# A change to a kernel

A Trainium2 kernel in Tile for eight cores. Each change is traced through the code before it is run; then its result is given, and at the end why.

## The inputs

From the reference program:

~~~python
kernel_name = 'mk_adaln_ffn_d1_seqx_r8_eb8bde'
~~~

The reference program's inputs, by name, type and shape, before any split over the cores:

~~~text
x: bfloat16 [128, 32, 256]
cond_2048: bfloat16 [128, 256]
L0_cond_W_ih: bfloat16 [256, 768]
L0_cond_W_hh: bfloat16 [256, 768]
L0_cond_b_ih: bfloat16 [768]
L0_cond_b_hh: bfloat16 [768]
L0_ffn_w_gate_up: bfloat16 [2048, 256]
L0_ffn_w_proj: bfloat16 [256, 1024]
~~~

## The kernel

This version passes the check below.

~~~python
import concourse.bass as bass
import concourse.tile as tile
from concourse import mybir
F32 = mybir.dt.float32
BF = mybir.dt.bfloat16
ACTF = mybir.ActivationFunctionType
ALU = mybir.AluOpType
ET = mybir.EngineType
B, T, D, H = 16, 32, 256, 1024
EPS = 1.1920928955078125e-07
CORES = ("core_a", "core_b", "hbm")
def input_shard_spec():
    return {
        "x": (CORES, None, None),
        "cond_2048": (CORES, None),
        "L0_ffn_w_gate_up": (CORES, None),
        "L0_ffn_w_proj": (None, CORES),
    }
def kernel(tc, ins, outs):
    nc = tc.nc
    x, cond = ins["x"], ins["cond_2048"]
    w_ih, w_hh = ins["L0_cond_W_ih"], ins["L0_cond_W_hh"]
    b_ih, b_hh = ins["L0_cond_b_ih"], ins["L0_cond_b_hh"]
    w_gu, w_pj = ins["L0_ffn_w_gate_up"], ins["L0_ffn_w_proj"]
    out = outs[0]
    group = [list(range(8))]
    with (
        tc.sbuf_pool(name="const", bufs=1) as cp,
        tc.sbuf_pool(name="work", bufs=4) as wp,
        tc.psum_pool(name="ring", bufs=1) as rp,
        tc.psum_pool(name="psum", bufs=4) as pp,
    ):
        ident = cp.tile([128, 128], BF, name="ident")
        xt = [cp.tile([128, 256], BF, name=f"xt{c}") for c in range(4)]
        wih_rn = cp.tile([128, 2, 2, 256], BF, name="wih_rn")
        wih_z = cp.tile([128, 2, 256], BF, name="wih_z")
        whh_rn = cp.tile([128, 2, 2, 256], BF, name="whh_rn")
        whh_z = cp.tile([128, 2, 256], BF, name="whh_z")
        whv = cp.tile([128, 2, 2, 256], BF, name="whv")
        ct = cp.tile([B, 256], BF, name="ct")
        bias = cp.tile([12, 128], BF, name="bias")
        wn = cp.tile([128, 12, 64], BF, name="wn")
        x2 = cp.tile([128, 2, T * B], BF, name="x2")
        x4 = cp.tile([128, 2, T * B], BF, name="x4")
        hT = cp.tile([128, 2, T * B], BF, name="hT")
        h0 = cp.tile([128, 2, B], BF, name="h0")
        H0 = cp.tile([128, 2, B], BF, name="H0")
        wsend = cp.tile([128, 768], BF, name="wsend")
        every = cp.tile([128, 8, 768], BF, name="every")
        selz = cp.tile([12, 6], BF, name="selz")
        sel4 = cp.tile([12, 6], BF, name="sel4")
        selRZ = cp.tile([12, 2, 2, B], BF, name="selRZ")
        selN = cp.tile([12, 2, B, 2], BF, name="selN")
        tRZ = cp.tile([128, 2, 2, B], F32, name="tRZ")
        tN = cp.tile([128, 2, B, 2], F32, name="tN")
        tr = [cp.tile([128, 2, B, 2], F32, name=f"tr{i}") for i in range(2)]
        ones = cp.tile([128, 1], BF, name="ones")
        mhalf = cp.tile([128, 1], F32, name="mhalf")
        warm = cp.tile([128, 8], F32, name="warm")
        pieces = [(4 * i, 4, 4) for i in range(7)] + [(28, 2, 8), (30, 1, 8), (31, 1, 4)]
        groups = [(0, 8), (8, 8), (16, 8), (24, 6), (30, 2)]
        recv = [cp.tile([128, n, 256], BF, name=f"recv{i}") for i, (_, n) in enumerate(groups)]
        xtail = {}
        Rb = rp.tile([128, 16, 2, B], F32, name="Rb")
        Zb = rp.tile([128, 16, 2, B], F32, name="Zb")
        Nb = [rp.tile([128, 8, 2, B, 2], F32, name=f"Nb{i}") for i in range(2)]
        def xsrc(t0, n):
            return x[:, t0 : t0 + n, :].rearrange("b t d -> t b d")
        def wsrc(w, g):
            return w[:, g * 256 : g * 256 + 256].rearrange("(k p) n -> p k n", p=128)
        nc.gpsimd.dma_start(out=bias[0:6, :], in_=b_ih[:].rearrange("(m p) -> m p", p=128))
        nc.gpsimd.dma_start(out=bias[6:12, :], in_=b_hh[:].rearrange("(m p) -> m p", p=128))
        nc.gpsimd.dma_start(out=ct[:], in_=cond[:, :])
        nc.sync.dma_start(out=wih_rn[:, :, 0, :], in_=wsrc(w_ih, 0))
        nc.scalar.dma_start(out=xt[0][:], in_=xsrc(0, 8))
        nc.sync.dma_start(out=wih_rn[:, :, 1, :], in_=wsrc(w_ih, 2))
        nc.scalar.dma_start(out=whh_rn[:, :, 0, :], in_=wsrc(w_hh, 0))
        nc.sync.dma_start(out=whh_rn[:, :, 1, :], in_=wsrc(w_hh, 2))
        nc.scalar.dma_start(out=wih_z[:], in_=wsrc(w_ih, 1))
        nc.sync.dma_start(out=whh_z[:], in_=wsrc(w_hh, 1))
        nc.sync.dma_start(
            out=wn[:, 0:8, :].rearrange("p (a g) e -> p a (g e)", a=2),
            in_=w_gu[:, :].rearrange("(a p) d -> p a d", p=128),
        )
        nc.sync.dma_start(
            out=wn[:, 8:12, :].rearrange("p (a g) e -> p a (g e)", a=2),
            in_=w_pj[:, :].rearrange("(a p) h -> p a h", p=128),
        )
        for c in range(1, 4):
            nc.sync.dma_start(out=xt[c][:], in_=xsrc(8 * c, 8))
        for i, (t0, n) in enumerate(groups):
            if n == 8:
                xtail[i] = xt[t0 // 8]
            else:
                xtail[i] = cp.tile([n * B, 256], BF, name=f"xtail{i}")
                nc.sync.dma_start(out=xtail[i][:], in_=xsrc(t0, n))
        nc.gpsimd.memset(ident[:], 0.0)
        nc.gpsimd.affine_select(
            out=ident[:], in_=ident[:], compare_op=ALU.not_equal, fill=1.0,
            base=0, pattern=[[-1, 128]], channel_multiplier=1,
        )
        nc.vector.memset(warm[:], 0.0)
        nc.scalar.activation(out=warm[:], in_=warm[:], func=ACTF.Silu)
        nc.vector.memset(ones[:], 1.0 / H)
        nc.vector.memset(mhalf[:], -0.5)
        for i in range(2):
            nc.vector.memset(tr[i][:], 0.0)
        nc.gpsimd.memset(selz[:], 0.0)
        nc.gpsimd.affine_select(
            out=selz[:], in_=selz[:], compare_op=ALU.not_equal, fill=2.0,
            base=-6, pattern=[[-1, 6]], channel_multiplier=1,
        )
        nc.gpsimd.affine_select(
            out=sel4[:], in_=selz[:], compare_op=ALU.not_equal, fill=4.0,
            base=0, pattern=[[-1, 6]], channel_multiplier=1,
        )
        nc.vector.tensor_copy(
            out=selN[:, :, :, 0], in_=selz[:, 4:6].unsqueeze(2).to_broadcast([12, 2, B])
        )
        nc.vector.tensor_copy(
            out=selN[:, :, :, 1], in_=sel4[:, 4:6].unsqueeze(2).to_broadcast([12, 2, B])
        )
        nc.gpsimd.affine_select(
            out=sel4[:], in_=selz[:], compare_op=ALU.not_equal, fill=2.0,
            base=0, pattern=[[-1, 6]], channel_multiplier=1,
        )
        nc.vector.tensor_copy(
            out=selRZ[:].rearrange("p g m b -> p (g m) b"), in_=sel4[:, 0:4].unsqueeze(2).to_broadcast([12, 4, B])
        )
        with (
            tc.collective(
                replica_groups=group,
                shared_outs=[every[:]] + [r[:] for r in recv],
                sems=1 + len(groups),
            ) as cc,
            tc.manual_schedule(engines={ET.PE, ET.Activation, ET.DVE, ET.Pool}),
        ):
            def mm(o, lhsT, rhs, start=False):
                nc.tensor.matmul(o, lhsT=lhsT, rhs=rhs, start=start, stop=False, skip_group_check=True)
            pe_q, gi_q, act_q, dve_q, pool_q = [], [], [], [], []
            def x_transpose(c):
                p = pp.tile([128, 2, 128], BF, name="g")
                for k in range(2):
                    nc.tensor.transpose(p[:, k, :], xt[c][:, k * 128 : (k + 1) * 128], ident[:])
                return p
            def gi(g, t0, n, par=None):
                ts = slice(t0 * B, (t0 + n) * B)
                items = []
                for m in range(2):
                    for k in range(2):
                        def one(m=m, k=k):
                            ms = slice(m * 128, m * 128 + 128)
                            if g == 2:
                                src = x4[:, k, ts].rearrange("p (t s b) -> p t s b", s=2, b=B)[:, :, par, :]
                                q = (t0 % 16) // 2
                                mm(Nb[par][:, q : q + n // 2, m, :, 1], wih_rn[:, k, 1, ms], src)
                            else:
                                src = x2[:, k, ts].rearrange("p (t b) -> p t b", b=B)
                                dst, w = (Rb, wih_rn[:, k, 0, ms]) if g == 0 else (Zb, wih_z[:, k, ms])
                                mm(dst[:, t0 % 16 : t0 % 16 + n, m, :], w, src)
                        items.append((max(32, n * B // (2 if g == 2 else 1)), one))
                return items
            def refill(g, t0, n, par=None):
                q = t0 % 16
                if g == 2:
                    o = Nb[par][:, q // 2 : (q + n) // 2].rearrange("p t m b s -> p t (m b s)")
                    i = tN[:].rearrange("p m b s -> p (m b s)").unsqueeze(1).to_broadcast([128, n // 2, 64])
                else:
                    o = (Rb if g == 0 else Zb)[:, q : q + n].rearrange("p t m b -> p t (m b)")
                    i = tRZ[:, 0 if g == 0 else 1].rearrange("p m b -> p (m b)").unsqueeze(1).to_broadcast([128, n, 32])
                nc.scalar.copy(o, i)
            def hr(t, w, v):
                for m in range(2):
                    for k in range(2):
                        mm(Rb[:, t % 16, m, :], w[:, k, 0, m * 128 : m * 128 + 128], v[:, k, :])
            def hn(t, w, v):
                for m in range(2):
                    for k in range(2):
                        mm(Nb[t % 2][:, (t % 16) // 2, m, :, :], w[:, k, 1, m * 128 : m * 128 + 128],
                           v[:, k, :].unsqueeze(2).to_broadcast([128, B, 2]))
            def hz(t, v):
                for m in range(2):
                    for k in range(2):
                        mm(Zb[:, t % 16, m, :], whh_z[:, k, m * 128 : m * 128 + 128], v[:, k, :])
            hm = [cp.tile([128, 8, n * B], BF, name=f"hm{i}") for i, (_, n) in enumerate(groups)]
            sq = [cp.tile([128, 8, n * B], BF, name=f"sq{i}") for i, (_, n) in enumerate(groups)]
            todo = [8 * n for _, n in groups]
            live = [0]
            def unit(i, j0):
                t0, n, nj = pieces[i]
                nt = n * B
                gr = [q for q, (g0, gn) in enumerate(groups) if g0 <= t0 < g0 + gn][0]
                off = (t0 - groups[gr][0]) * B
                st = {}
                def pe(a):
                    if a == 0:
                        st["g"] = pp.tile([128, 2, nj, nt], F32, name="g")
                    j = j0 + a
                    for s in range(2):
                        for k in range(2):
                            o = k * 256 + (j % 2) * 128
                            mm(st["g"][:, s, a, :], every[:, 4 * s + j // 2, o : o + 128], hT[:, k, t0 * B : t0 * B + nt],
                               start=a == 0 and s == 0 and k == 0)
                    if a == nj - 1:
                        act_q.append((60 + nj * nt * 0.84, b))
                def b():
                    sl = wp.tile([128, nj, nt], BF, name="sl")
                    nc.scalar.activation(out=sl[:], in_=st["g"][:, 0], func=ACTF.Silu, scale=0.5)
                    hj = hm[gr][:, j0 : j0 + nj, off : off + nt]
                    def c():
                        nc.vector.tensor_mul(hj, sl[:], st["g"][:, 1])
                        live[0] -= 1
                    def d():
                        nc.vector.tensor_mul(sq[gr][:, j0 : j0 + nj, off : off + nt], hj, hj)
                        todo[gr] -= nj * n
                        if todo[gr] == 0:
                            pe_q[0:0] = [(288, lambda j=j: proj(gr, j), j == 0) for j in range(8)]
                    dve_q.append((70 + nj * nt * 1.04, c))
                    dve_q.append((70 + nj * nt * 0.52, d))
                return [(4 * max(32, nt), lambda a=a: pe(a), a == 0) for a in range(nj)]
            po = {}
            def proj(i, j):
                t0, n = groups[i]
                nt = n * B
                if j == 0:
                    po[i] = pp.tile([128, 257], F32, name="g")
                    for jj in range(8):
                        mm(po[i][:nt, 256:257], sq[i][:, jj, :], ones[:], start=jj == 0)
                p = po[i]
                mm(p[:nt, 0:256], hm[i][:, j, :], every[:, j, 512:768])
                if j == 0:
                    ms = wp.tile([128, 1], F32, name="ms")
                    inv = wp.tile([128, 1], F32, name="inv")
                    ot = wp.tile([128, 256], BF, name="ot")
                    st = {"f": f"{i}"}
                    def e():
                        nc.vector.tensor_scalar_add(ms[:nt], p[:nt, 256:257], 4 * EPS)
                        pool_q.append(lambda: nc.gpsimd.tensor_tensor(
                            out=inv[:nt], in0=ms[:nt], in1=mhalf[:nt], op=ALU.pow))
                    po[i, "v"] = (inv, ot)
                    dve_q.insert(0, (75, e))
                if j == 7:
                    inv, ot = po[i, "v"]
                    def f(h):
                        cs = slice(128 * h, 128 * h + 128)
                        nc.vector.scalar_tensor_tensor(out=ot[:nt, cs], in0=p[:nt, cs], scalar=inv[:nt],
                                                       in1=xtail[i][:nt, cs], op0=ALU.mult, op1=ALU.add)
                        if h:
                            live[0] -= 1
                            pool_q.append(lambda: send(i, ot))
                    dve_q.append((260, lambda: f(0)))
                    dve_q.append((260, lambda: f(1)))
            def send(i, ot):
                t0, n = groups[i]
                nt = n * B
                cc.remote_dma_broadcast_einops(recv[i][:], ot[:nt], remote_sem=cc.sems[1 + i],
                                               repeat="R (t b) f -> S (R b) t f", sizes={"t": n, "b": B})
                cc.wait_inc(cc.sems[1 + i], 16, acquire=[recv[i][:]])
                nc.sync.dma_start(out=out[:, t0 : t0 + n, :], in_=recv[i][:])
            def run_pe(budget):
                while pe_q and budget > 0:
                    cost, f, need = pe_q[0]
                    if need and live[0] >= 4:
                        break
                    pe_q.pop(0)
                    live[0] += need
                    f()
                    budget -= cost
            def flush(q, budget=None):
                while q:
                    if budget is not None:
                        if q[0][0] > budget:
                            break
                        budget -= q[0][0]
                        q.pop(0)[1]()
                    else:
                        q.pop(0)()
            asum = cp.tile([128, 12], F32, name="asum")
            sc = cp.tile([128, 12], BF, name="scl")
            hf = cp.tile([128, 2, 12], F32, name="hf")
            m1 = cp.tile([128, 12, 64], BF, name="m1")
            m2 = cp.tile([128, 12, 64], BF, name="m2")
            wq = cp.tile([128, 12, 64], BF, name="wq")
            qdone = []
            def quant_items():
                qs = [slice(4 * i, 4 * i + 4) for i in range(3)]
                def bc(v, q):
                    return v[:, q].unsqueeze(2).to_broadcast([128, 4, 64])
                def red(q):
                    nc.vector.tensor_reduce(out=asum[:, q], in_=wn[:, q], axis=mybir.AxisListType.X, op=ALU.add,
                                            apply_absolute_value=True)
                def scales():
                    nc.vector.tensor_scalar(out=sc[:], in0=asum[:], scalar1=1.0 / 64, scalar2=1e-8, op0=ALU.mult, op1=ALU.max)
                    nc.vector.tensor_scalar_mul(hf[:, 0], sc[:], 0.5)
                    nc.vector.tensor_scalar_mul(hf[:, 1], sc[:], -0.5)
                def cmp1(q):
                    nc.vector.tensor_tensor(out=m1[:, q], in0=wn[:, q], in1=bc(hf[:, 0], q), op=ALU.is_gt)
                def cmp2(q):
                    nc.vector.tensor_tensor(out=m2[:, q], in0=wn[:, q], in1=bc(hf[:, 1], q), op=ALU.is_lt)
                    def pl():
                        nc.gpsimd.tensor_tensor(out=m1[:, q], in0=m1[:, q], in1=m2[:, q], op=ALU.subtract)
                        nc.gpsimd.tensor_tensor(out=wq[:, q], in0=m1[:, q], in1=bc(sc, q), op=ALU.mult)
                        qdone.append(q)
                    pool_q.append(pl)
                its = [(330, lambda q=q: red(q)) for q in qs] + [(200, scales)]
                for q in qs:
                    its += [(330, lambda q=q: cmp1(q)), (330, lambda q=q: cmp2(q))]
                return its
            def quant_transpose():
                p = pp.tile([128, 768], BF, name="g")
                w = wq[:].rearrange("p g e -> p (g e)")
                for k in range(2):
                    for a in range(2):
                        nc.tensor.transpose(p[:, k * 256 + a * 128 : k * 256 + a * 128 + 128],
                                            w[:, a * 256 + k * 128 : a * 256 + k * 128 + 128], ident[:])
                for a in range(2):
                    nc.tensor.transpose(p[:, 512 + a * 128 : 640 + a * 128], w[:, 512 + a * 128 : 640 + a * 128], ident[:])
                act_q.insert(0, (380, lambda: (nc.scalar.copy(wsend[:, 384:768], p[:, 384:768]), pool_q.append(wgather))))
                act_q.insert(0, (380, lambda: nc.scalar.copy(wsend[:, 0:384], p[:, 0:384])))
            def wgather():
                cc.remote_dma_broadcast_einops(every[:], wsend[:], remote_sem=cc.sems[0], repeat="R p f -> S p R f")
                cc.wait_inc(cc.sems[0], 16, acquire=[every[:]])
            def open_bank(dst, n, s, w):
                mm(dst, bias[:], s.unsqueeze(1).to_broadcast([12, n, w]), start=True)
            sN = selN[:].rearrange("p m b s -> p (m b s)")
            open_bank(Rb[:].rearrange("p t m b -> p t (m b)"), 16, selRZ[:, 0].rearrange("p m b -> p (m b)"), 32)
            open_bank(Nb[0][:].rearrange("p t m b s -> p t (m b s)"), 8, sN, 64)
            p0 = x_transpose(0)
            nc.vector.tensor_scalar_mul(x2[:, :, 0:32], p0[:, :, 0:32], 2.0)
            nc.vector.tensor_scalar_mul(x4[:, :, 0:32], p0[:, :, 0:32], 4.0)
            pc = pp.tile([128, 2, B], BF, name="g")
            for k in range(2):
                nc.tensor.transpose(pc[:, k, :], ct[:, k * 128 : (k + 1) * 128], ident[:B, :B])
            nc.vector.tensor_scalar_mul(H0[:], pc[:], 2.0)
            nc.vector.tensor_copy(h0[:], pc[:])
            nc.vector.tensor_scalar_mul(x2[:, :, 32:128], p0[:, :, 32:128], 2.0)
            nc.vector.tensor_scalar_mul(x4[:, :, 32:128], p0[:, :, 32:128], 4.0)
            for _, f in gi(0, 0, 2) + gi(2, 0, 2, 0):
                f()
            nc.gpsimd.tensor_scalar_mul(whv[:], whh_rn[:], 0.5)
            dve_q.extend(quant_items())
            wt, queued = None, set()
            fill, refills = [], []
            h_prev = h0[:]
            u = v = None
            ob = None
            for t in range(T):
                Rt, Nt, Zt = Rb[:, t % 16], Nb[t % 2][:, (t % 16) // 2], Zb[:, t % 16]
                trt = tr[t % 2]
                if t == 0:
                    hr(0, whh_rn, H0)
                    hn(0, whh_rn, H0)
                    open_bank(Zb[:].rearrange("p t m b -> p t (m b)"), 16, selRZ[:, 1].rearrange("p m b -> p (m b)"), 32)
                    for _, f in gi(1, 0, 2):
                        f()
                    hz(0, H0)
                else:
                    hr(t, whh_rn, u)
                    hn(t, whh_rn, u)
                    hz(t, Hs)
                nc.scalar.activation(out=trt[:, :, :, 1], in_=Rt, func=ACTF.Tanh, scale=0.25)
                if t:
                    flush(dve_q, 480)
                nc.vector.tensor_tensor_scan(
                    out=Nt.rearrange("p m b s -> p (m b s)"), data0=trt[:].rearrange("p m b s -> p (m b s)"),
                    data1=Nt.rearrange("p m b s -> p (m b s)"), initial=0.0, op0=ALU.mult, op1=ALU.add)
                tz = wp.tile([128, 2, B], F32, name="tz")
                nc.scalar.activation(out=tz[:], in_=Zt, func=ACTF.Tanh, scale=0.25)
                if refills:
                    a = refills.pop(0)
                    refill(*a)
                    gi_q.extend(gi(*a))
                v = wp.tile([128, 2, B], BF, name="v")
                nc.vector.scalar_tensor_tensor(out=v[:], in0=tz[:], scalar=1.0, in1=h_prev, op0=ALU.add, op1=ALU.mult)
                if t:
                    flush(dve_q, 210)
                nc.scalar.activation(out=Nt[:, :, :, 1], in_=Nt[:, :, :, 1], func=ACTF.Tanh, scale=0.25)
                u = wp.tile([128, 2, B], BF, name="u")
                nc.vector.scalar_tensor_tensor(out=u[:], in0=tz[:], scalar=1.0, in1=Nt[:, :, :, 1], op0=ALU.subtract,
                                               op1=ALU.mult, reverse0=True)
                Hs = hT[:, :, t * B : (t + 1) * B]
                nc.vector.scalar_tensor_tensor(out=Hs, in0=v[:], scalar=1.0 if t == 0 else 0.5, in1=u[:],
                                               op0=ALU.mult, op1=ALU.add)
                if t == 0:
                    open_bank(Nb[1][:].rearrange("p t m b s -> p t (m b s)"), 8, sN, 64)
                    for _, f in gi(2, 0, 2, 1) + gi(0, 2, 6) + gi(1, 2, 6) + gi(2, 2, 6, 1):
                        f()
                    fill.append((2, 2, 6, 0))
                    pt = pp.tile([128, 128], F32, name="g")
                    mm(pt[:, 0:64], bias[:], selN[:].rearrange("p m b s -> p (m b s)"), start=True)
                    mm(pt[:, 64:128], bias[:], selRZ[:].rearrange("p g m b -> p (g m b)"))
                    act_q.append((160, lambda: nc.scalar.copy(tN[:].rearrange("p m b s -> p (m b s)"), pt[:, 0:64])))
                    act_q.append((160, lambda: nc.scalar.copy(tRZ[:].rearrange("p g m b -> p (g m b)"), pt[:, 64:128])))
                if 1 <= t <= 3:
                    p = x_transpose(t)
                    cs = slice(t * 128, t * 128 + 128)
                    act_q.append((300, lambda cs=cs, p=p: nc.scalar.mul(out=x2[:, :, cs], in_=p[:], mul=2.0)))
                    act_q.append((300, lambda cs=cs, p=p: nc.scalar.mul(out=x4[:, :, cs], in_=p[:], mul=4.0)))
                if 1 <= t <= 3:
                    fill.extend([(0, 8 * t, 8), (1, 8 * t, 8), (2, 8 * t, 8, 0), (2, 8 * t, 8, 1)] if t == 1 else [])
                if t == 9:
                    fill.extend([(0, 16, 8), (1, 16, 8), (2, 16, 8, 0), (2, 16, 8, 1)])
                if t == 17:
                    fill.extend([(0, 24, 8), (1, 24, 8), (2, 24, 8, 0), (2, 24, 8, 1)])
                for j, a in enumerate(fill):
                    if a[0] != 2 or a[3] != t % 2:
                        if a[1] >= 16:
                            refills.append(a)
                        else:
                            gi_q.extend(gi(*a))
                        fill.pop(j)
                        break
                if len(qdone) == 3 and wt is None:
                    wt = t
                    quant_transpose()
                for i, (t0, n, nj) in enumerate(pieces):
                    if i not in queued and t >= t0 + n and wt is not None and t >= wt + 5:
                        queued.add(i)
                        for j0 in range(0, 8, nj):
                            pe_q.extend(unit(i, j0))
                spent = 0
                while gi_q and spent < 300:
                    cost, f = gi_q.pop(0)
                    f()
                    spent += cost
                run_pe((1000 if wt is None or t < wt + 8 else 1300) - spent)
                flush(act_q, 620)
                flush(pool_q)
                if t + 1 < T:
                    hr(t + 1, whh_rn if t == 0 else whv, v)
                    hn(t + 1, whh_rn if t == 0 else whv, v)
                h_prev = Hs
            for i, (t0, n, nj) in enumerate(pieces):
                if i not in queued:
                    for j0 in range(0, 8, nj):
                        pe_q.extend(unit(i, j0))
            while pe_q or act_q or dve_q or pool_q:
                run_pe(1100)
                flush(act_q, 1e9)
                flush(dve_q, 1e9)
                flush(pool_q)
~~~

## The check

Each version is built for the chip and then run in the instruction-level simulator with its race detector on. The run must end, and the outputs must be finite and agree with the reference within bounds. A version can fail by a data race, a semaphore race, a deadlock, NaN or inf, wrong values, a read of memory that it has not written, or a refusal by the build. The simulator fills memory that was never written with NaN and refuses most reads of bytes that still belong to an earlier tile. Tile gives a tile its slot at its first write; tiles of one tag take their slots in the order in which the code first writes them, while other ready work may be reordered; a deadlock over slots is found when the kernel is built.

## Change 1, to the kernel above

~~~diff
--- before.py
+++ after.py
@@ -32,10 +32,9 @@
     ):
         ident = cp.tile([128, 128], BF, name="ident")
         xt = [cp.tile([128, 256], BF, name=f"xt{c}") for c in range(4)]
-        wih_rn = cp.tile([128, 2, 2, 256], BF, name="wih_rn")
-        wih_z = cp.tile([128, 2, 256], BF, name="wih_z")
-        whh_rn = cp.tile([128, 2, 2, 256], BF, name="whh_rn")
-        whh_z = cp.tile([128, 2, 256], BF, name="whh_z")
+        wih = cp.tile([128, 2, 768], BF, name="wih")
+        whh_rz = cp.tile([128, 2, 512], BF, name="whh_rz")
+        whh_n = cp.tile([128, 2, 256], BF, name="whh_n")
         whv = cp.tile([128, 2, 2, 256], BF, name="whv")
         ct = cp.tile([B, 256], BF, name="ct")
         bias = cp.tile([12, 128], BF, name="bias")
@@ -47,8 +46,7 @@
         H0 = cp.tile([128, 2, B], BF, name="H0")
         wsend = cp.tile([128, 768], BF, name="wsend")
         every = cp.tile([128, 8, 768], BF, name="every")
-        selz = cp.tile([12, 6], BF, name="selz")
-        sel4 = cp.tile([12, 6], BF, name="sel4")
+        eye2 = cp.tile([12, 12], BF, name="eye2")
         selRZ = cp.tile([12, 2, 2, B], BF, name="selRZ")
         selN = cp.tile([12, 2, B, 2], BF, name="selN")
         tRZ = cp.tile([128, 2, 2, B], F32, name="tRZ")
@@ -66,18 +64,15 @@
         Nb = [rp.tile([128, 8, 2, B, 2], F32, name=f"Nb{i}") for i in range(2)]
         def xsrc(t0, n):
             return x[:, t0 : t0 + n, :].rearrange("b t d -> t b d")
-        def wsrc(w, g):
-            return w[:, g * 256 : g * 256 + 256].rearrange("(k p) n -> p k n", p=128)
+        def wsrc(w, lo, hi):
+            return w[:, lo:hi].rearrange("(k p) n -> p k n", p=128)
+        nc.sync.dma_start(out=wih[:], in_=wsrc(w_ih, 0, 768))
+        nc.scalar.dma_start(out=ct[:], in_=cond[:, :])
         nc.gpsimd.dma_start(out=bias[0:6, :], in_=b_ih[:].rearrange("(m p) -> m p", p=128))
         nc.gpsimd.dma_start(out=bias[6:12, :], in_=b_hh[:].rearrange("(m p) -> m p", p=128))
-        nc.gpsimd.dma_start(out=ct[:], in_=cond[:, :])
-        nc.sync.dma_start(out=wih_rn[:, :, 0, :], in_=wsrc(w_ih, 0))
-        nc.scalar.dma_start(out=xt[0][:], in_=xsrc(0, 8))
-        nc.sync.dma_start(out=wih_rn[:, :, 1, :], in_=wsrc(w_ih, 2))
-        nc.scalar.dma_start(out=whh_rn[:, :, 0, :], in_=wsrc(w_hh, 0))
-        nc.sync.dma_start(out=whh_rn[:, :, 1, :], in_=wsrc(w_hh, 2))
-        nc.scalar.dma_start(out=wih_z[:], in_=wsrc(w_ih, 1))
-        nc.sync.dma_start(out=whh_z[:], in_=wsrc(w_hh, 1))
+        nc.sync.dma_start(out=xt[0][:], in_=xsrc(0, 8))
+        nc.scalar.dma_start(out=whh_rz[:], in_=wsrc(w_hh, 0, 512))
+        nc.sync.dma_start(out=whh_n[:], in_=wsrc(w_hh, 512, 768))
         nc.sync.dma_start(
             out=wn[:, 0:8, :].rearrange("p (a g) e -> p a (g e)", a=2),
             in_=w_gu[:, :].rearrange("(a p) d -> p a d", p=128),
@@ -94,39 +89,28 @@
             else:
                 xtail[i] = cp.tile([n * B, 256], BF, name=f"xtail{i}")
                 nc.sync.dma_start(out=xtail[i][:], in_=xsrc(t0, n))
-        nc.gpsimd.memset(ident[:], 0.0)
+        nc.vector.memset(warm[:], 0.0)
+        nc.vector.memset(ident[:], 0.0)
+        nc.vector.memset(eye2[:], 0.0)
+        nc.scalar.activation(out=warm[:], in_=warm[:], func=ACTF.Silu)
         nc.gpsimd.affine_select(
             out=ident[:], in_=ident[:], compare_op=ALU.not_equal, fill=1.0,
             base=0, pattern=[[-1, 128]], channel_multiplier=1,
         )
-        nc.vector.memset(warm[:], 0.0)
-        nc.scalar.activation(out=warm[:], in_=warm[:], func=ACTF.Silu)
+        nc.gpsimd.affine_select(
+            out=eye2[:], in_=eye2[:], compare_op=ALU.not_equal, fill=2.0,
+            base=0, pattern=[[-1, 12]], channel_multiplier=1,
+        )
         nc.vector.memset(ones[:], 1.0 / H)
         nc.vector.memset(mhalf[:], -0.5)
         for i in range(2):
             nc.vector.memset(tr[i][:], 0.0)
-        nc.gpsimd.memset(selz[:], 0.0)
-        nc.gpsimd.affine_select(
-            out=selz[:], in_=selz[:], compare_op=ALU.not_equal, fill=2.0,
-            base=-6, pattern=[[-1, 6]], channel_multiplier=1,
-        )
-        nc.gpsimd.affine_select(
-            out=sel4[:], in_=selz[:], compare_op=ALU.not_equal, fill=4.0,
-            base=0, pattern=[[-1, 6]], channel_multiplier=1,
-        )
-        nc.vector.tensor_copy(
-            out=selN[:, :, :, 0], in_=selz[:, 4:6].unsqueeze(2).to_broadcast([12, 2, B])
-        )
-        nc.vector.tensor_copy(
-            out=selN[:, :, :, 1], in_=sel4[:, 4:6].unsqueeze(2).to_broadcast([12, 2, B])
-        )
-        nc.gpsimd.affine_select(
-            out=sel4[:], in_=selz[:], compare_op=ALU.not_equal, fill=2.0,
-            base=0, pattern=[[-1, 6]], channel_multiplier=1,
-        )
-        nc.vector.tensor_copy(
-            out=selRZ[:].rearrange("p g m b -> p (g m) b"), in_=sel4[:, 0:4].unsqueeze(2).to_broadcast([12, 4, B])
-        )
+        def rows(lo, n):
+            return eye2[:, lo : lo + n].unsqueeze(2).to_broadcast([12, n, B])
+        nc.vector.tensor_tensor(out=selRZ[:].rearrange("p g m b -> p (g m) b"), in0=rows(0, 4), in1=rows(6, 4), op=ALU.add)
+        nc.vector.tensor_copy(out=selN[:, :, :, 0], in_=rows(10, 2))
+        nc.vector.scalar_tensor_tensor(out=selN[:, :, :, 1], in0=rows(4, 2), scalar=2.0, in1=rows(10, 2),
+                                       op0=ALU.mult, op1=ALU.add)
         with (
             tc.collective(
                 replica_groups=group,
@@ -143,23 +127,31 @@
                 for k in range(2):
                     nc.tensor.transpose(p[:, k, :], xt[c][:, k * 128 : (k + 1) * 128], ident[:])
                 return p
-            def gi(g, t0, n, par=None):
+            def gi(g, t0, n, par=None, start=False):
                 ts = slice(t0 * B, (t0 + n) * B)
+                q = t0 % 16
                 items = []
                 for m in range(2):
                     for k in range(2):
                         def one(m=m, k=k):
-                            ms = slice(m * 128, m * 128 + 128)
+                            w = wih[:, k, g * 256 + m * 128 : g * 256 + m * 128 + 128]
+                            st = start and m == 0 and k == 0
                             if g == 2:
                                 src = x4[:, k, ts].rearrange("p (t s b) -> p t s b", s=2, b=B)[:, :, par, :]
-                                q = (t0 % 16) // 2
-                                mm(Nb[par][:, q : q + n // 2, m, :, 1], wih_rn[:, k, 1, ms], src)
+                                mm(Nb[par][:, q // 2 : (q + n) // 2, m, :, 1], w, src, start=st)
                             else:
                                 src = x2[:, k, ts].rearrange("p (t b) -> p t b", b=B)
-                                dst, w = (Rb, wih_rn[:, k, 0, ms]) if g == 0 else (Zb, wih_z[:, k, ms])
-                                mm(dst[:, t0 % 16 : t0 % 16 + n, m, :], w, src)
+                                mm((Rb if g == 0 else Zb)[:, q : q + n, m, :], w, src, start=st)
                         items.append((max(32, n * B // (2 if g == 2 else 1)), one))
                 return items
+            def bias_mm(g, t0, n, par=None):
+                q = t0 % 16
+                if g == 2:
+                    mm(Nb[par][:, q // 2 : (q + n) // 2].rearrange("p t m b s -> p t (m b s)"), bias[:],
+                       selN[:].rearrange("p m b s -> p (m b s)").unsqueeze(1).to_broadcast([12, n // 2, 64]))
+                else:
+                    mm((Rb if g == 0 else Zb)[:, q : q + n].rearrange("p t m b -> p t (m b)"), bias[:],
+                       selRZ[:, g].rearrange("p m b -> p (m b)").unsqueeze(1).to_broadcast([12, n, 32]))
             def refill(g, t0, n, par=None):
                 q = t0 % 16
                 if g == 2:
@@ -167,21 +159,28 @@
                     i = tN[:].rearrange("p m b s -> p (m b s)").unsqueeze(1).to_broadcast([128, n // 2, 64])
                 else:
                     o = (Rb if g == 0 else Zb)[:, q : q + n].rearrange("p t m b -> p t (m b)")
-                    i = tRZ[:, 0 if g == 0 else 1].rearrange("p m b -> p (m b)").unsqueeze(1).to_broadcast([128, n, 32])
+                    i = tRZ[:, g].rearrange("p m b -> p (m b)").unsqueeze(1).to_broadcast([128, n, 32])
                 nc.scalar.copy(o, i)
-            def hr(t, w, v):
+            def wb(g, half, m, k):
+                ms = slice(m * 128, m * 128 + 128)
+                if half:
+                    return whv[:, k, 0 if g == 0 else 1, ms]
+                if g == 2:
+                    return whh_n[:, k, ms]
+                return whh_rz[:, k, g * 256 + m * 128 : g * 256 + m * 128 + 128]
+            def hr(t, half, v):
                 for m in range(2):
                     for k in range(2):
-                        mm(Rb[:, t % 16, m, :], w[:, k, 0, m * 128 : m * 128 + 128], v[:, k, :])
-            def hn(t, w, v):
+                        mm(Rb[:, t % 16, m, :], wb(0, half, m, k), v[:, k, :])
+            def hn(t, half, v):
                 for m in range(2):
                     for k in range(2):
-                        mm(Nb[t % 2][:, (t % 16) // 2, m, :, :], w[:, k, 1, m * 128 : m * 128 + 128],
+                        mm(Nb[t % 2][:, (t % 16) // 2, m, :, :], wb(2, half, m, k),
                            v[:, k, :].unsqueeze(2).to_broadcast([128, B, 2]))
             def hz(t, v):
                 for m in range(2):
                     for k in range(2):
-                        mm(Zb[:, t % 16, m, :], whh_z[:, k, m * 128 : m * 128 + 128], v[:, k, :])
+                        mm(Zb[:, t % 16, m, :], wb(1, False, m, k), v[:, k, :])
             hm = [cp.tile([128, 8, n * B], BF, name=f"hm{i}") for i, (_, n) in enumerate(groups)]
             sq = [cp.tile([128, 8, n * B], BF, name=f"sq{i}") for i, (_, n) in enumerate(groups)]
             todo = [8 * n for _, n in groups]
@@ -277,35 +276,41 @@
                         q.pop(0)()
             asum = cp.tile([128, 12], F32, name="asum")
             sc = cp.tile([128, 12], BF, name="scl")
-            hf = cp.tile([128, 2, 12], F32, name="hf")
+            hf = cp.tile([128, 12], F32, name="hf")
+            sg = cp.tile([128, 12, 64], BF, name="sg")
+            aw = cp.tile([128, 12, 64], BF, name="aw")
             m1 = cp.tile([128, 12, 64], BF, name="m1")
-            m2 = cp.tile([128, 12, 64], BF, name="m2")
             wq = cp.tile([128, 12, 64], BF, name="wq")
-            qdone = []
-            def quant_items():
-                qs = [slice(4 * i, 4 * i + 4) for i in range(3)]
-                def bc(v, q):
-                    return v[:, q].unsqueeze(2).to_broadcast([128, 4, 64])
-                def red(q):
-                    nc.vector.tensor_reduce(out=asum[:, q], in_=wn[:, q], axis=mybir.AxisListType.X, op=ALU.add,
-                                            apply_absolute_value=True)
-                def scales():
-                    nc.vector.tensor_scalar(out=sc[:], in0=asum[:], scalar1=1.0 / 64, scalar2=1e-8, op0=ALU.mult, op1=ALU.max)
-                    nc.vector.tensor_scalar_mul(hf[:, 0], sc[:], 0.5)
-                    nc.vector.tensor_scalar_mul(hf[:, 1], sc[:], -0.5)
-                def cmp1(q):
-                    nc.vector.tensor_tensor(out=m1[:, q], in0=wn[:, q], in1=bc(hf[:, 0], q), op=ALU.is_gt)
-                def cmp2(q):
-                    nc.vector.tensor_tensor(out=m2[:, q], in0=wn[:, q], in1=bc(hf[:, 1], q), op=ALU.is_lt)
-                    def pl():
-                        nc.gpsimd.tensor_tensor(out=m1[:, q], in0=m1[:, q], in1=m2[:, q], op=ALU.subtract)
-                        nc.gpsimd.tensor_tensor(out=wq[:, q], in0=m1[:, q], in1=bc(sc, q), op=ALU.mult)
-                        qdone.append(q)
-                    pool_q.append(pl)
-                its = [(330, lambda q=q: red(q)) for q in qs] + [(200, scales)]
-                for q in qs:
-                    its += [(330, lambda q=q: cmp1(q)), (330, lambda q=q: cmp2(q))]
-                return its
+            qwork = [("red", i) for i in range(6)] + [("scales", 0)] + [("cmp", i) for i in range(6)] + [("mul", i) for i in range(6)]
+            qcost = {"red": 133, "scales": 80, "cmp": 133, "mul": 67}
+            def bc(v, q):
+                return v[:, q].unsqueeze(2).to_broadcast([128, q.stop - q.start, 64])
+            def qsign(q):
+                nc.scalar.activation(out=sg[:, q], in_=wn[:, q], func=ACTF.Sign)
+            def qabs(q):
+                nc.scalar.activation(out=aw[:, q], in_=wn[:, q], func=ACTF.Abs)
+            def quant(budget):
+                while qwork and budget >= 66 + qcost[qwork[0][0]]:
+                    kind, i0 = qwork.pop(0)
+                    cost, i1 = 66 + qcost[kind], i0 + 1
+                    while qwork and qwork[0][0] == kind and cost + qcost[kind] <= budget:
+                        i1 = qwork.pop(0)[1] + 1
+                        cost += qcost[kind]
+                    budget -= cost
+                    q = slice(2 * i0, 2 * i1)
+                    if kind == "red":
+                        nc.vector.tensor_reduce(out=asum[:, q], in_=wn[:, q], axis=mybir.AxisListType.X, op=ALU.add,
+                                                apply_absolute_value=True)
+                    elif kind == "scales":
+                        nc.vector.tensor_scalar(out=sc[:], in0=asum[:], scalar1=1.0 / 64, scalar2=1e-8, op0=ALU.mult, op1=ALU.max)
+                        nc.vector.tensor_scalar_mul(hf[:], sc[:], 0.5)
+                        for p in range(3):
+                            p = slice(4 * p, 4 * p + 4)
+                            nc.gpsimd.tensor_tensor(out=sg[:, p], in0=sg[:, p], in1=bc(sc, p), op=ALU.mult)
+                    elif kind == "cmp":
+                        nc.vector.tensor_tensor(out=m1[:, q], in0=aw[:, q], in1=bc(hf, q), op=ALU.is_gt)
+                    else:
+                        nc.vector.tensor_mul(wq[:, q], m1[:, q], sg[:, q])
             def quant_transpose():
                 p = pp.tile([128, 768], BF, name="g")
                 w = wq[:].rearrange("p g e -> p (g e)")
@@ -320,25 +325,28 @@
             def wgather():
                 cc.remote_dma_broadcast_einops(every[:], wsend[:], remote_sem=cc.sems[0], repeat="R p f -> S p R f")
                 cc.wait_inc(cc.sems[0], 16, acquire=[every[:]])
-            def open_bank(dst, n, s, w):
-                mm(dst, bias[:], s.unsqueeze(1).to_broadcast([12, n, w]), start=True)
-            sN = selN[:].rearrange("p m b s -> p (m b s)")
-            open_bank(Rb[:].rearrange("p t m b -> p t (m b)"), 16, selRZ[:, 0].rearrange("p m b -> p (m b)"), 32)
-            open_bank(Nb[0][:].rearrange("p t m b s -> p t (m b s)"), 8, sN, 64)
-            p0 = x_transpose(0)
-            nc.vector.tensor_scalar_mul(x2[:, :, 0:32], p0[:, :, 0:32], 2.0)
-            nc.vector.tensor_scalar_mul(x4[:, :, 0:32], p0[:, :, 0:32], 4.0)
             pc = pp.tile([128, 2, B], BF, name="g")
             for k in range(2):
                 nc.tensor.transpose(pc[:, k, :], ct[:, k * 128 : (k + 1) * 128], ident[:B, :B])
             nc.vector.tensor_scalar_mul(H0[:], pc[:], 2.0)
             nc.vector.tensor_copy(h0[:], pc[:])
-            nc.vector.tensor_scalar_mul(x2[:, :, 32:128], p0[:, :, 32:128], 2.0)
-            nc.vector.tensor_scalar_mul(x4[:, :, 32:128], p0[:, :, 32:128], 4.0)
-            for _, f in gi(0, 0, 2) + gi(2, 0, 2, 0):
-                f()
-            nc.gpsimd.tensor_scalar_mul(whv[:], whh_rn[:], 0.5)
-            dve_q.extend(quant_items())
+            p0 = x_transpose(0)
+            for lo, hi in ((0, 64), (64, 128)):
+                nc.vector.tensor_scalar_mul(x2[:, :, lo:hi], p0[:, :, lo:hi], 2.0)
+                nc.vector.tensor_scalar_mul(x4[:, :, lo:hi], p0[:, :, lo:hi], 4.0)
+            def now(items):
+                for _, f in items:
+                    f()
+            def quarter(c):
+                t0 = 4 * c
+                its = []
+                for g, par in ((0, None), (2, 0), (2, 1), (1, None)):
+                    its += gi(g, t0, 4, par) + [(128, lambda g=g, par=par: bias_mm(g, t0, 4, par))]
+                return its
+            now(gi(0, 0, 4, start=True))
+            bias_mm(0, 0, 4)
+            now(gi(2, 0, 4, 0, start=True))
+            bias_mm(2, 0, 4, 0)
             wt, queued = None, set()
             fill, refills = [], []
             h_prev = h0[:]
@@ -348,19 +356,21 @@
                 Rt, Nt, Zt = Rb[:, t % 16], Nb[t % 2][:, (t % 16) // 2], Zb[:, t % 16]
                 trt = tr[t % 2]
                 if t == 0:
-                    hr(0, whh_rn, H0)
-                    hn(0, whh_rn, H0)
-                    open_bank(Zb[:].rearrange("p t m b -> p t (m b)"), 16, selRZ[:, 1].rearrange("p m b -> p (m b)"), 32)
-                    for _, f in gi(1, 0, 2):
-                        f()
+                    hr(0, False, H0)
+                    now(gi(1, 0, 4, start=True))
+                    bias_mm(1, 0, 4)
+                    hn(0, False, H0)
                     hz(0, H0)
                 else:
-                    hr(t, whh_rn, u)
-                    hn(t, whh_rn, u)
+                    hr(t, False, u)
+                    hn(t, False, u)
                     hz(t, Hs)
                 nc.scalar.activation(out=trt[:, :, :, 1], in_=Rt, func=ACTF.Tanh, scale=0.25)
-                if t:
-                    flush(dve_q, 480)
+                if t == 1:
+                    for g, w in ((0, whh_rz[:, :, 0:256]), (1, whh_n[:])):
+                        nc.vector.tensor_scalar_mul(whv[:, :, g, :], w, 0.5)
+                elif t:
+                    quant(480) if qwork else flush(dve_q, 480)
                 nc.vector.tensor_tensor_scan(
                     out=Nt.rearrange("p m b s -> p (m b s)"), data0=trt[:].rearrange("p m b s -> p (m b s)"),
                     data1=Nt.rearrange("p m b s -> p (m b s)"), initial=0.0, op0=ALU.mult, op1=ALU.add)
@@ -373,7 +383,7 @@
                 v = wp.tile([128, 2, B], BF, name="v")
                 nc.vector.scalar_tensor_tensor(out=v[:], in0=tz[:], scalar=1.0, in1=h_prev, op0=ALU.add, op1=ALU.mult)
                 if t:
-                    flush(dve_q, 210)
+                    quant(210) if qwork else flush(dve_q, 210)
                 nc.scalar.activation(out=Nt[:, :, :, 1], in_=Nt[:, :, :, 1], func=ACTF.Tanh, scale=0.25)
                 u = wp.tile([128, 2, B], BF, name="u")
                 nc.vector.scalar_tensor_tensor(out=u[:], in0=tz[:], scalar=1.0, in1=Nt[:, :, :, 1], op0=ALU.subtract,
@@ -382,35 +392,33 @@
                 nc.vector.scalar_tensor_tensor(out=Hs, in0=v[:], scalar=1.0 if t == 0 else 0.5, in1=u[:],
                                                op0=ALU.mult, op1=ALU.add)
                 if t == 0:
-                    open_bank(Nb[1][:].rearrange("p t m b s -> p t (m b s)"), 8, sN, 64)
-                    for _, f in gi(2, 0, 2, 1) + gi(0, 2, 6) + gi(1, 2, 6) + gi(2, 2, 6, 1):
-                        f()
-                    fill.append((2, 2, 6, 0))
+                    now(gi(2, 0, 4, 1, start=True))
+                    bias_mm(2, 0, 4, 1)
+                    act_q.append((420, lambda: qsign(slice(0, 6))))
+                    act_q.append((420, lambda: qsign(slice(6, 12))))
+                    act_q.append((420, lambda: qabs(slice(0, 6))))
+                    act_q.append((420, lambda: qabs(slice(6, 12))))
+                if 1 <= t <= 3:
+                    gi_q.extend(quarter(t))
+                if 2 <= t <= 4:
+                    p = x_transpose(t - 1)
+                    cs = slice((t - 1) * 128, t * 128)
+                    act_q.append((300, lambda cs=cs, p=p: nc.scalar.mul(out=x2[:, :, cs], in_=p[:], mul=2.0)))
+                    act_q.append((300, lambda cs=cs, p=p: nc.scalar.mul(out=x4[:, :, cs], in_=p[:], mul=4.0)))
+                if t == 7:
                     pt = pp.tile([128, 128], F32, name="g")
                     mm(pt[:, 0:64], bias[:], selN[:].rearrange("p m b s -> p (m b s)"), start=True)
                     mm(pt[:, 64:128], bias[:], selRZ[:].rearrange("p g m b -> p (g m b)"))
                     act_q.append((160, lambda: nc.scalar.copy(tN[:].rearrange("p m b s -> p (m b s)"), pt[:, 0:64])))
                     act_q.append((160, lambda: nc.scalar.copy(tRZ[:].rearrange("p g m b -> p (g m b)"), pt[:, 64:128])))
-                if 1 <= t <= 3:
-                    p = x_transpose(t)
-                    cs = slice(t * 128, t * 128 + 128)
-                    act_q.append((300, lambda cs=cs, p=p: nc.scalar.mul(out=x2[:, :, cs], in_=p[:], mul=2.0)))
-                    act_q.append((300, lambda cs=cs, p=p: nc.scalar.mul(out=x4[:, :, cs], in_=p[:], mul=4.0)))
-                if 1 <= t <= 3:
-                    fill.extend([(0, 8 * t, 8), (1, 8 * t, 8), (2, 8 * t, 8, 0), (2, 8 * t, 8, 1)] if t == 1 else [])
-                if t == 9:
-                    fill.extend([(0, 16, 8), (1, 16, 8), (2, 16, 8, 0), (2, 16, 8, 1)])
-                if t == 17:
-                    fill.extend([(0, 24, 8), (1, 24, 8), (2, 24, 8, 0), (2, 24, 8, 1)])
+                if t >= 8 and t % 4 == 0 and t + 8 < T:
+                    fill.extend([(0, t + 8, 4), (1, t + 8, 4), (2, t + 8, 4, 0), (2, t + 8, 4, 1)])
                 for j, a in enumerate(fill):
                     if a[0] != 2 or a[3] != t % 2:
-                        if a[1] >= 16:
-                            refills.append(a)
-                        else:
-                            gi_q.extend(gi(*a))
+                        refills.append(a)
                         fill.pop(j)
                         break
-                if len(qdone) == 3 and wt is None:
+                if not qwork and wt is None:
                     wt = t
                     quant_transpose()
                 for i, (t0, n, nj) in enumerate(pieces):
@@ -419,7 +427,7 @@
                         for j0 in range(0, 8, nj):
                             pe_q.extend(unit(i, j0))
                 spent = 0
-                while gi_q and spent < 300:
+                while gi_q and spent < 640:
                     cost, f = gi_q.pop(0)
                     f()
                     spent += cost
@@ -427,8 +435,8 @@
                 flush(act_q, 620)
                 flush(pool_q)
                 if t + 1 < T:
-                    hr(t + 1, whh_rn if t == 0 else whv, v)
-                    hn(t + 1, whh_rn if t == 0 else whv, v)
+                    hr(t + 1, t > 0, v)
+                    hn(t + 1, t > 0, v)
                 h_prev = Hs
             for i, (t0, n, nj) in enumerate(pieces):
                 if i not in queued:
~~~

### Trace

1. The diff, hunk by hunk.
- Tiles: `wih_rn`/`wih_z`/`whh_rn`/`whh_z` become `wih` [128,2,768], `whh_rz` and `whh_n`. `selz`/`sel4` become `eye2` [12,12].
- Loads: merged and reordered over the sync, scalar and gpsimd queues. `wsrc` takes `lo, hi`.
- Selectors: `selRZ` and `selN` are built from `eye2` on DVE.
- `gi` gains `start`. `bias_mm` is new and writes a slice of `Rb`, `Zb` or `Nb`.
- `wb` picks the weight slice. `hr`/`hn` take `half`.
- Quantisation: `sg` and `aw` come from ScalarE through `act_q`. `quant(budget)` replaces the items in `dve_q`. `m2` and `qdone` go.
- Preamble: `pc` comes before `p0`. `open_bank` is gone; four timesteps are opened with `start=True`.
- Step loop: `whv` is written at t = 1, `quarter(t)` is queued at t = 1..3, and `x_transpose(t - 1)` runs at t = 2..4. `pt` moves to t = 7, refills start at t = 8, and the `gi_q` limit goes from 300 to 640.

2. Selectors. `eye2` holds 2.0 where p = j. `selRZ` adds `rows(0, 4)` and `rows(6, 4)`, giving 2 at p = j and 2 at p = j + 6, as before. `selN` slot 0 is `rows(10, 2)`, the hidden bias times 2. Slot 1 is 2·`rows(4, 2)` + `rows(10, 2)`, so 4 and 2, equal to the old values. All operands start at partition 0 in SBUF. `eye2` is zeroed on DVE before the `affine_select` on Pool, and Tile orders that pair.

3. Weights. `wih[:, k, g*256 + m*128 ...]` covers 0..767 with g = 0, 1, 2. `whh_rz` covers 0..511 for r and z, and `whh_n` covers 512..767 of the source. `whv` index 0 is r and 1 is n, matching `wb`. At t = 1 `whv` is written in the DVE section, and its first reader is `hr(2, True, v)` at the end of t = 1. The end of t = 0 passes `t > 0` = False, so it reads the unhalved weights.

4. Do the bank bits still hold without `open_bank`? `Rb` is 16·2·16·4 = 2048 bytes, one bank. `gi(0, 0, 4, start=True)` sets start only for m = 0, k = 0. The Trainium skill says that such a matmul clears the bits over the whole bank, and that a later one without the flag overwrites where the bit is clear. So m = 1, then `bias_mm`, then later quarters first overwrite and then add. For `Nb`, `gi` writes slot 1 and `bias_mm` covers both slots, so slot 0 is overwritten and slot 1 added. `hr(0)` follows `gi` and `bias_mm` for `Rb`, `hn(0)` follows those for `Nb[0]`, and `hz(0)` follows those for `Zb`. `Nb[1]` is opened at t = 0 before `hn(1)`. This closes.

5. Are `sg` and `aw` written before they are read? `act_q` at t = 0 receives four items of 420. `flush(act_q, 620)` pops one, leaves 200, and breaks at the next 420. So sign(0:6) is emitted at t = 0, sign(6:12) at t = 1, abs(0:6) at t = 2 and abs(6:12) at t = 3.

`quant` by hand: t = 1 runs one red in the 210 slot (199). t = 2 runs three reds (465) and one more. t = 3 runs the sixth red (199), then scales (146), leaving 135, and then cmp 0 in the 210 slot. Scales reads `sg`, whose last writer is t = 1; cmp 0 reads `aw[0:2]`, written at t = 2. t = 4 runs cmp 1 to 3 and cmp 4, after abs(6:12). `qwork` empties at t = 6. This ordering holds.

6. The same queue carries the scaled copies of x. At t = 2 the lines `act_q.append((300, ... x2[:, :, cs] ...` and the one for `x4` join behind the two abs items, with `cs` = 128:256, timesteps 8..15. At t = 2 the flush emits abs(0:6) and leaves 200, and the next item costs 420. At t = 3 it emits abs(6:12), leaves 200, and breaks before the 300 item. Chunk 1 of `x2` and `x4` is therefore first written at the end of t = 4, where 300 + 300 fits 620.

7. When does PE first read chunk 1? `quarter(c)` costs 4·64 + 128 = 384 for g = 0, 4·32 + 128 = 256 for each parity of g = 2, and 384 for g = 1; the total is 1280. The loop is `while gi_q and spent < 640`.
- t = 1: `quarter(1)` gives 384 + 256 = 640 and stops.
- t = 2: the rest, 256 + 384 = 640, stops. `quarter(2)` is waiting.
- t = 3: `quarter(2)` starts with `gi(0, 8, 4)`, which reads `x2[:, k, 128:192]`. Its `gi(2, 8, 4, 0)` then reads `x4[:, k, 128:192]`.

The read is emitted one step before the write, since step 6 puts the write at the end of t = 4.

8. Does another line write those bytes earlier? Before the loop, only `x2[:, :, lo:hi]` with 0:64 and 64:128 is written, which is timesteps 0..7. No memset covers `x2` or `x4`. Nothing else flushes `act_q` within the loop, and `quant_transpose` inserts into it only after t = 6. Could reordering save it? PE and Activation are both in `manual_schedule`, and dependencies come from the access history in code order, so the read has no producer to wait for; the later copy can only be ordered after it. The suspicion stands. At t = 4 the second half of `quarter(2)` also reads 128:192 before that step's flush.

9. Remaining places. PSUM tag `g`: `pc`, `p0`, chunk 1 and chunk 2 fill four slots; chunk 3 at t = 4 takes the slot of `pc`, whose readers `H0` and `h0` are long emitted. Refills from t = 8 target t0 = 16 and up, four steps each, and take their bias from `tRZ`/`tN`, queued at t = 7. By then the copies at 300 each (t = 4, 5, 6) have drained. No earlier failure is visible there. The SBUF growth is small.

10. Weighing. The bank protocol, the selectors and the quantisation order close. The read of `x2[:, :, 128:192]` at t = 3 precedes its only write on every schedule. Those bytes are never-written memory, filled with NaN, and they are an operand of the matmuls into `Rb` for timesteps 8..11. The forecast is a read of unwritten memory; NaN in later hidden states and outputs is the nearest alternative label.

Verdict before the run: it reads memory that it has not written, or goes out of bounds (chance of passing: 4 in 100).

### Result

The version read memory that it had not written, or went out of bounds.

~~~text
concourse.bass_interp.WorkerFailure: Worker process crashed during simulation: 1 (exit code 1), 2 (exit code 1), 3 (exit code 1), 4 (exit code 1), 5 (exit code 1), 6 (exit code 1), 7 (exit code 1), 8 (exit code 1)
Worker 1 raised RuntimeError: Attempt to read data for sbuf tensor x2_118 (id: 18) accessed memory that's uninitialized
(The other workers' errors are in this exception's `raised`, and on stderr.)
~~~

## Trying a fix

Steps 6 to 8 find it: `x2_118` is `x2`, read at 128:192 by `quarter(2)` at t = 3, before t = 4's copy. Same slip: two 380 inserts at t = 6 push `tRZ`/`tN` to t = 9, after `refill`. Delay quarters 2 and 3; put `tRZ`/`tN` first.

~~~diff
--- before.py
+++ after.py
@@ -399,6 +399,6 @@
                     act_q.append((420, lambda: qabs(slice(0, 6))))
                     act_q.append((420, lambda: qabs(slice(6, 12))))
-                if 1 <= t <= 3:
-                    gi_q.extend(quarter(t))
+                if t in (1, 5, 6):
+                    gi_q.extend(quarter(max(1, t - 3)))
                 if 2 <= t <= 4:
                     p = x_transpose(t - 1)
@@ -410,6 +410,6 @@
                     mm(pt[:, 0:64], bias[:], selN[:].rearrange("p m b s -> p (m b s)"), start=True)
                     mm(pt[:, 64:128], bias[:], selRZ[:].rearrange("p g m b -> p (g m b)"))
-                    act_q.append((160, lambda: nc.scalar.copy(tN[:].rearrange("p m b s -> p (m b s)"), pt[:, 0:64])))
-                    act_q.append((160, lambda: nc.scalar.copy(tRZ[:].rearrange("p g m b -> p (g m b)"), pt[:, 64:128])))
+                    act_q.insert(0, (160, lambda: nc.scalar.copy(tN[:].rearrange("p m b s -> p (m b s)"), pt[:, 0:64])))
+                    act_q.insert(0, (160, lambda: nc.scalar.copy(tRZ[:].rearrange("p g m b -> p (g m b)"), pt[:, 64:128])))
                 if t >= 8 and t % 4 == 0 and t + 8 < T:
                     fill.extend([(0, t + 8, 4), (1, t + 8, 4), (2, t + 8, 4, 0), (2, t + 8, 4, 1)])
~~~

Chunk 1 is written at the end of t = 4. `quarter(2)` then runs at t = 5 and 6, before step 8, and `quarter(3)` at t = 7 and 8, before step 12. `tRZ` and `tN` take 320 of 620 at t = 7, two steps before the first refill. The second `wsend` copy moves to t = 8 and chunk 3 to t = 9, before t = 11 and t = 17 need them. The untested selectors, bank openings and quantisation are the remaining risk. Chance of passing: 85 in 100.

The patched version passed the check.

The run confirms that the two hunks together pass; not run on a chip. The patch cures the read by delaying it behind its write. It gives up the early start of `quarter(2)` and `quarter(3)`, now t = 5 and t = 7, and moves the second `wsend` copy, with `wgather`, from t = 7 to t = 8. The `tRZ`/`tN` hunk was not tested alone, so its fault rests on the count.

## Why change 1 failed

The rule comes from the code and the message: Tile takes dependencies in code order, so a read traced before its only write waits for nothing. In the first kernel, chunk 1 was queued and emitted at t = 1, behind no long items, and read at t = 2. A chip would be harmed: PE would multiply whatever SBUF held into `Rb`.

The trace in hindsight. The forecast was right, and by the true cause. Steps 6 to 8 decided it.

Step 8, "only after t = 6": `quant_transpose` inserts at t = 6 itself.

Step 9, "(t = 4, 5, 6) have drained": the two 380 items inserted at t = 6 take the front, one at t = 6 and one at t = 7. Chunk 3 goes out at t = 8, and the `tN`/`tRZ` copies at t = 9.

Because of that delay, step 9 also missed a later fault in the refills it checked: the first `refill` reads `tRZ` at t = 9 before that step's flush (not run). The patched version lacks it: `tRZ` and `tN` are emitted at t = 7.

To carry over. When work is added to a budgeted emission queue, simulate the queue step by step, front insertions included, and compare the step that emits each producer with the step that emits its first reader, and where both fall in one step, compare their order within it.
